# A change to a kernel

A Trainium2 kernel in raw Bass. Each change is traced through the code before it is run; then its result is given, and at the end why.

## The inputs

From the reference program:

~~~python
kernel_name = 'mk_macaron_d1_jaxref_r8_382a0a'
~~~

The reference program's inputs, by name, type and shape:

~~~text
L0_attn_x: float32 [1, 1024, 256]
L0_attn_Wq: float32 [256, 256]
L0_attn_Wk: float32 [256, 64]
L0_attn_Wv: float32 [256, 64]
L0_attn_Wo: float32 [256, 256]
L0_attn_bo: float32 [256]
L0_ffn_router_weight: float32 [8, 256]
L0_ffn_e_score_correction_bias: float32 [8]
L0_ffn_gate_w: float32 [8, 176, 256]
L0_ffn_up_w: float32 [8, 176, 256]
L0_ffn_down_w: float32 [8, 256, 176]
L0_ffn_shared_gate_w: float32 [352, 256]
L0_ffn_shared_up_w: float32 [352, 256]
L0_ffn_shared_down_w: float32 [256, 352]
~~~

## The kernel

This version passes the check below. Parts that the changes do not touch are left out, as marked.

~~~python
from contextlib import ExitStack
import concourse.bass as bass
from concourse import mybir
F32 = mybir.dt.float32
F32R = mybir.dt.float32r
BF16 = mybir.dt.bfloat16
I32 = mybir.dt.int32
ALU = mybir.AluOpType
ACT = mybir.ActivationFunctionType
AX_X = mybir.AxisListType.X
P = 128
T = 1024
TT = T // P
H = 256
HC = H // P
E = 8
NG = 4
I_MOE = 176
I_SHARED = 352
SH_BLOCKS = -(-I_SHARED // P)
RT_BLOCKS = E * I_MOE // P
BLOCKS = SH_BLOCKS + RT_BLOCKS
HALF = 512
STEPS = 2 * BLOCKS
LAST = BLOCKS - 2
GU = 4 * P
WB = GU + H
SCALE = 2.5
EPS = 1e-5
HEADS = 16
KV = 4
QG = HEADS // KV
D = 16
UNITS = TT * KV
QK_SCALE = 0.25
NEG = -1e30
GR = 2 * D
C_WQ = 0
C_WK = C_WQ + HC * QG * P
C_WV = C_WK + HC * P
C_WO = C_WV + HC * KV * D
C_RW = C_WO + QG * H
C_END = C_RW + HC * E
def macaron_kernel(nc, x_in, w_blocks, w_small, row_kind, router_bias, out_bias, out):
    with ExitStack() as ctx:
        def sb(name, shape, dt=F32, stack=ctx):
            return stack.enter_context(nc.sbuf_tensor(name, shape, dt))
        def sem(name):
            return ctx.enter_context(nc.semaphore(name))
        psum = ctx.enter_context(nc.psum_tensor("psum", [P, 8, 512], F32))
        bank = [psum[:, i, :] for i in range(8)]
        x = sb("x", [P, TT, H])
        xh = sb("xh", [P, HC, T], F32R)
# ... lines 54 to 61 left out
        zeros = sb("zeros", [P, 512], BF16)
# ... lines 63 to 66 left out
        kinds = sb("kinds", [P, 2])
        rbias = sb("rbias", [P, E])
        obias = sb("obias", [P, H])
        bst = sb("bst", [P, TT, 6])
        mv = sb("mv", [P, TT, 2])
        ve = sb("ve", [P, TT])
        lnv = sb("lnv", [P, TT])
        rs = sb("rs", [P, TT])
        nt = sb("nt", [P, 2, TT])
# ... lines 76 to 87 left out
            qs = sb("qs", [P, QG, T], F32R, attn_stack)
            qh = sb("qh", [P, 2, HALF], F32R, attn_stack)
            qb = sb("qb", [P, 2, HALF], F32, attn_stack)
# ... lines 91 to 95 left out
            vf = sb("vf", [P, TT + 1, KV, D], F32, attn_stack)
            vd = sb("vd", [P, TT, KV, D], F32, attn_stack)
            vc = sb("vc", [P, TT + 1, KV, GR], F32R, attn_stack)
            vdc = sb("vdc", [P, TT, KV, GR], F32R, attn_stack)
# ... lines 100 to 114 left out
        cw_dram = nc.dram_tensor("cw_dram", (TT * E, P), F32, kind="Internal").ap()
        s_x = [sem(f"s_x{k}") for k in range(2)]
        s_w = [sem(f"s_w{k}") for k in range(3)]
        s_small = sem("s_small")
        s_router = sem("s_router")
        s_rh = sem("s_rh")
        s_rl = sem("s_rl")
        s_const = sem("s_const")
        s_pool = sem("s_pool")
        s_ah = sem("s_ah")
        s_al = sem("s_al")
        s_dve = sem("s_dve")
        s_ve = sem("s_ve")
        s_ln = sem("s_ln")
        s_rs = sem("s_rs")
        s_xn = sem("s_xn")
        s_xt = sem("s_xt")
        s_xh = sem("s_xh")
        s_xl = sem("s_xl")
        s_lp = sem("s_lp")
# ... lines 135 to 153 left out
        s_down = sem("s_down")
        s_fin = sem("s_fin")
        s_xb = sem("s_xb")
        s_kp = sem("s_kp")
        s_kh = sem("s_kh")
        s_kl = sem("s_kl")
        s_vp = sem("s_vp")
        s_v = sem("s_v")
        s_qp = sem("s_qp")
        s_qh = sem("s_qh")
        s_qb = sem("s_qb")
        s_qs = sem("s_qs")
        s_pads = sem("s_pads")
        s_ring = [sem(f"s_ring{k}") for k in range(2)]
        s_qk = sem("s_qk")
        s_sel = sem("s_sel")
        s_nm = sem("s_nm")
        s_exp = sem("s_exp")
# ... lines 172 to 175 left out
        s_vz = sem("s_vz")
        s_vd = sem("s_vd")
        s_vch = sem("s_vch")
        s_vcl = sem("s_vcl")
        s_vr = [sem(f"s_vr{k}") for k in range(2)]
# ... lines 181 to 191 left out
        PAIRS = TT // 2
        block = ctx.enter_context(nc.Block())
        def small_part(k):
            return slice(k * C_RW // 3, (k + 1) * C_RW // 3)
# ... lines 196 to 199 left out
        def diagonal(v, k):
            return v[:, k, :].rearrange("p (g n) -> p g n", g=KV)[:, :, 0:GR]
# ... lines 202 to 209 left out
        def stage_of(b):
            return (b > 0) + (b > 4)
        N_CWB = [sum(len(expert_runs(b)) for b in range(RT_BLOCKS) if stage_of(b) == k) for k in range(3)]
        @block.sync
        def _(sp):
            x_tiles = x_in.rearrange("a (t p) h -> p (a t) h", p=P)
            sp.dma_start(x[:, 0:4, :], x_tiles[:, 0:4, :]).then_inc(s_x[0], 16)
            sp.dma_start(wraw[:, 0, :], w_blocks[:, 0, :]).then_inc(s_w[0], 16)
            sp.dma_start(x[:, 4:8, :], x_tiles[:, 4:8, :]).then_inc(s_x[1], 16)
            sp.dma_start(wraw[:, 1, :], w_blocks[:, 1, :]).then_inc(s_w[1], 16)
            sp.dma_start(wsm[:, C_RW:C_END], w_small[:, C_RW:C_END]).then_inc(s_router, 16)
            sp.dma_start(kinds[:], row_kind).then_inc(s_const, 16)
            sp.dma_start(rbias[:], router_bias.partition_broadcast(P)).then_inc(s_const, 16)
            sp.dma_start(obias[:], out_bias.partition_broadcast(P)).then_inc(s_const, 16)
            sp.dma_start(wsm[:, 0:C_RW], w_small[:, 0:C_RW]).then_inc(s_small, 16)
            for b in range(2, BLOCKS, 3):
                sp.dma_start(wraw[:, b:b + 3, :], w_blocks[:, b:b + 3, :]).then_inc(s_w[2], 16)
            def combine_weights(f):
                sp.wait_ge(s_cwc, f + 1)
                sp.dma_start(cw_dram, cwt[:]).then_inc(s_cwd, 16)
                sp.wait_ge(s_cwd, 16 * (f + 1))
                rows = cw_dram.rearrange("(e t) p -> e (t p)", e=E)
                for b in range(RT_BLOCKS):
                    if f == 0 and b == RT_BLOCKS - 3:
                        sp.wait_ge(s_al, 3)
                    for at, n, e in expert_runs(b):
                        sp.dma_start(cwb[at:at + n, b + 1, :], rows[e, :].partition_broadcast(n)).then_inc(s_cwb[stage_of(b)], 16)
            def to_places(i, k, first=False):
                if not first:
                    sp.wait_ge(s_qs, 2 * QG)
                    sp.wait_ge(s_kl, 2)
                    sp.wait_ge(s_qk, 4 * i - 4)
                alone = isinstance(i, int) and i == 0
                a = P if alone else 0
                w = slice(0, P) if alone else bass.ds(i * P - P, 2 * P)
                sp.dma_start(qring[:, k, :].rearrange("p (h q) -> p h q", h=QG).bitcast(F32), qs[:, :, bass.ds(i * P, P)].bitcast(F32)).then_inc(s_ring[k], 16)
                sp.dma_start(khring[:, k, a:2 * P].bitcast(F32), kh[:, w].bitcast(F32)).then_inc(s_ring[k], 16)
                sp.dma_start(klring[:, k, a:2 * P].bitcast(F32), kl[:, w].bitcast(F32)).then_inc(s_ring[k], 16)
                if not first:
                    sp.wait_ge(s_vcl, 4)
                    sp.wait_ge(s_av, 4 * i - 4)
                for dst, src in ((vprev, vc), (vdiff, vdc)):
                    v = src[:, bass.ds(i, 1), :, :].rearrange("p a g w -> p (a g) w")
                    sp.dma_start(diagonal(dst, k).bitcast(F32), v.bitcast(F32)).then_inc(s_vr[k], 16)
            combine_weights(0)
            sp.wait_ge(s_qs, QG)
            sp.wait_ge(s_kl, 1)
            sp.wait_ge(s_vcl, 2)
            to_places(0, 0, True)
            to_places(1, 1, True)
            with sp.Fori(1, TT // 2) as j:
                for k in range(2):
                    to_places(2 * j + k, k)
            combine_weights(1)
            out_tiles = out.rearrange("a (t p) h -> p (a t) h", p=P)
            for b in range(PAIRS):
                sp.wait_ge(s_fin, PAIRS + b + 1)
                sp.dma_start(out_tiles[:, 2 * b:2 * b + 2, :], x[:, 2 * b:2 * b + 2, :]).then_inc(s_out, 16)
            sp.wait_ge(s_out, 16 * PAIRS)
        @block.gpsimd
        def _(pool):
            pool.memset(ident[:], 0.0).then_inc(s_pool, 1)
            pool.memset(zeros[:], 0.0)
            pool.memset(negs[:, 0:P], 1.0 / 32)
            pool.memset(negs[:, P:2 * P], NEG)
            pool.memset(tie4[:], 1.0).then_inc(s_pool, 1)
            pool.memset(tie8[:], 1.0).then_inc(s_pool, 1)
            pool.wait_ge(s_pool, 3)
            pool.affine_select(out=ident[:], in_=ident[:], compare_op=ALU.not_equal, fill=1.0, base=0,
# ... lines 279 to 301 left out
            def low_parts(f):
                n = BLOCKS * f + 1
                low_gate_up(2, 0, n + 2)
                with pool.Fori(1, LAST // 2) as j:
                    for k in range(2):
                        low_gate_up(2 * j + k + 1, 1 - k, n + 2 * j + k + 1)
                        low_down(2 * j + k, k, n + 2 * j + k)
                low_gate_up(LAST + 1, 1, n + LAST + 1)
                low_down(LAST, 0, n + LAST)
                low_down(LAST + 1, 1, n + LAST + 1)
# ... lines 312 to 321 left out
            pool.memset(vf[:, 0, :, :], 0.0)
            pool.memset(vc[:, 0, :, :].bitcast(F32), 0.0).then_inc(s_vz, 1)
            pool.wait_ge(s_vz, 1)
            for h in range(2):
                a, z = h * TT // 2, (h + 1) * TT // 2
                pool.wait_ge(s_v, h + 1)
                pool.tensor_tensor(vd[:, a:z], vf[:, a + 1:z + 1, :, :], vf[:, a:z, :, :], ALU.subtract).then_inc(s_vd, 1)
                pool.wait_ge(s_vch, 2 * h + 1)
                pool.tensor_tensor(vc[:, a + 1:z + 1, :, D:GR], vf[:, a + 1:z + 1, :, :],
                                   vc[:, a + 1:z + 1, :, 0:D].bitcast(F32), ALU.subtract).then_inc(s_vcl, 1)
                pool.wait_ge(s_vch, 2 * h + 2)
                pool.tensor_tensor(vdc[:, a:z, :, D:GR], vd[:, a:z], vdc[:, a:z, :, 0:D].bitcast(F32),
                                   ALU.subtract).then_inc(s_vcl, 1)
# ... lines 335 to 346 left out
            def heads_low(i):
# ... lines 348 to 350 left out
                pool.tensor_tensor(ol[:], att[:], oh[:].bitcast(F32), ALU.subtract).then_inc(s_ol, 1)
                xs = x[:, i, :] if isinstance(i, int) else x[:, bass.ds(i, 1), :].rearrange("p a n -> p (a n)")
                pool.tensor_tensor(xs, xs, obias[:], ALU.add).then_inc(s_xb, 1)
            def unit_pair(j, first=False):
                for k in range(8):
# ... lines 356 to 359 left out
                    own_tile(j, k, first)
            unit_pair(0, True)
            with pool.Fori(1, TT // 2) as j:
                unit_pair(j)
            heads_low(TT - 1)
            low_parts(1)
        @block.scalar
        def _(act):
            def prep(p):
                if p:
                    act.preload_act_table_set("natural_log_exp_and_others")
                for h in range(2):
                    ts = slice(h * TT // 2, (h + 1) * TT // 2)
                    act.wait_ge(s_ve, 2 * p + h + 1)
                    act.activation(lnv[:, ts], ve[:, ts], ACT.Ln).then_inc(s_ln, 1)
                    act.wait_ge(s_ln, 4 * p + 2 * h + 1)
                    act.activation(rs[:, ts], lnv[:, ts], ACT.Exp, scale=-0.5).then_inc(s_ln, 1)
                    if p == 0 and h == 0:
                        first_blocks(0, 0)
                    for b in (2 * h, 2 * h + 1):
                        act.wait_ge(s_xt, PAIRS * p + b + 1)
                        act.activation(xh[:, :, 2 * P * b:2 * P * (b + 1)],
                                       bank[b].rearrange("p (c n) -> p c n", c=HC), ACT.Copy).then_inc(s_xh, 1)
            def high_gate_up(b, r, last):
                if last is not None:
                    act.wait_ge(s_u, last + 1)
                act.activation(wh[:, r, 0:GU], block_cols(b, 0, GU), ACT.Copy).then_inc(s_guh, 1)
            def high_down(b, r, last):
                if last is not None:
                    act.wait_ge(s_down, last + 1)
                act.activation(wh[:, r, GU:WB], block_cols(b, GU, WB), ACT.Copy).then_inc(s_dwh, 1)
            def half_step(f, j, k, first=False, last=False):
                s = STEPS * f + 4 * j + k
                act.wait_ge(s_g, s + 1)
                if not first:
                    act.wait_ge(s_hl, s - 3)
                act.activation(act_h[:, k, :], bank[4 + 2 * (k % 2)], ACT.Silu).then_inc(s_silu, 1)
                if first:
                    if k == 3:
                        high_gate_up(2, 0, s - 1)
                elif last:
                    if k == 0:
                        high_gate_up(LAST + 1, 1, s - 1)
                elif k % 2 == 0:
                    high_gate_up(2 * j + k // 2 + 1, (k // 2 + 1) % 2, s - 1)
                act.wait_ge(s_h, s + 1)
                if not first:
                    act.wait_ge(s_down, s - 3)
                act.activation(hh[:, k, :], act_h[:, k, :], ACT.Copy).then_inc(s_hh, 1)
                if last:
                    if k < 2:
                        high_down(LAST + k, k, s - 2)
                elif k % 2 == 0 and not first:
                    high_down(2 * j + k // 2, k // 2, s - 2)
            def first_blocks(f, b):
                if f == 0:
                    act.wait_ge(s_w[b], 16)
                high_gate_up(b, b, STEPS * f - 2 + b if f else None)
                high_down(b, b, STEPS * f - 2 + b if f else None)
            def ffn(f):
                def split_small(k):
                    if f == 0:
                        act.activation(ah[:, small_part(k)], wsm[:, small_part(k)], ACT.Copy).then_inc(s_ah, 1)
                half_step(f, 0, 0, first=True)
                if f == 0:
                    act.wait_ge(s_small, 16)
                split_small(0)
                half_step(f, 0, 1, first=True)
                split_small(1)
                act.wait_ge(s_logit, f + 1)
                act.activation(r8[:, 0, :], r8[:, 1, :], ACT.Exp, scale=-1.0).then_inc(s_er, 1)
                half_step(f, 0, 2, first=True)
                split_small(2)
                if f == 0:
                    act.wait_ge(s_w[2], 16 * 4)
                half_step(f, 0, 3, first=True)
                half_step(f, 1, 0)
                act.wait_ge(s_cwt, f + 1)
                act.activation(cwt[:], bank[7][0:TT * E, 0:P], ACT.Copy).then_inc(s_cwc, 1)
                for k in range(1, 4):
                    half_step(f, 1, k)
                with act.Fori(2, LAST // 2) as j:
                    for k in range(4):
                        half_step(f, j, k)
                for k in range(4):
                    half_step(f, LAST // 2, k, last=True)
            act.preload_act_table_set("natural_log_exp_and_others")
            prep(0)
            first_blocks(0, 1)
            act.wait_ge(s_router, 16)
            act.activation(rw[:, :, 0, :], wsm[:, C_RW:C_END].rearrange("p (c e) -> p c e", c=HC), ACT.Copy).then_inc(s_rh, 1)
            ffn(0)
            prep(1)
            for h in range(2):
                a, z = h * TT // 2, (h + 1) * TT // 2
                act.wait_ge(s_kp, h + 1)
                act.activation(kh[:, HALF * h:HALF * (h + 1)], bank[4], ACT.Copy).then_inc(s_kh, 1)
                act.wait_ge(s_v, h + 1)
                act.activation(vc[:, a + 1:z + 1, :, 0:D], vf[:, a + 1:z + 1, :, :], ACT.Copy).then_inc(s_vch, 1)
                act.wait_ge(s_vd, h + 1)
                act.activation(vdc[:, a:z, :, 0:D], vd[:, a:z], ACT.Copy).then_inc(s_vch, 1)
                for g in range(QG):
                    n = QG * h + g
                    act.wait_ge(s_qp, n + 1)
                    if n >= 2:
                        act.wait_ge(s_qs, n - 1)
                    b = bank[5 + g % 2]
                    act.activation(qh[:, n % 2, :], b, ACT.Copy, scale=QK_SCALE)
                    act.activation(qb[:, n % 2, :], b, ACT.Copy, scale=kinds[:, 0:1]).then_inc(s_qb, 1)
            for b in range(2):
                first_blocks(1, b)
            def unit(j, k, first=False):
                u = 8 * j + k
                s = k % 2
                if not (first and k == 0):
                    probs_high(u - 1, 1 - s, first and k < 3)
                if k in (1, 5) and not (first and k == 1):
                    inverse_sums(2 * j + (-1 if k == 1 else 0))
                act.wait_ge(s_nm, u + 1)
                if not (first and k < 2):
                    act.wait_ge(s_pt, u - 1)
                if k % 4 == 0 and not first:
                    act.wait_ge(s_rexp, 2 * j + k // 4 - 1)
                for h in range(QG):
                    lo = (h % 2) * 2 * P
                    i = act.activation(prob[:, s, h * P:(h + 1) * P], bank[2 * s + h // 2][:, lo:lo + P],
                                       ACT.Exp, bias=nmax[:, s, h:h + 1], accum_out=psums[:, k // 4, k % 4, h:h + 1])
                i.then_inc(s_exp, 1)
                if k in (2, 6) and not (first and k == 2):
                    heads_high(2 * j + (-1 if k == 2 else 0))
            def probs_high(u, s, first):
                act.wait_ge(s_pt, u + 1)
                if not first:
                    act.wait_ge(s_av, u - 1)
                act.activation(pall[:, s, 0, :], bank[4], ACT.Copy).then_inc(s_pah, 1)
            def inverse_sums(i):
                act.wait_ge(s_rt, i + 1)
                if not (isinstance(i, int) and i == 0):
                    act.wait_ge(s_att, i)
                act.activation(rden[:], bank[7], ACT.Copy).then_inc(s_rden, 1)
            def heads_high(i):
                act.wait_ge(s_att, i + 1)
                if not (isinstance(i, int) and i == 0):
                    act.wait_ge(s_wo, i)
                act.activation(oh[:], att[:], ACT.Copy).then_inc(s_oh, 1)
            for k in range(8):
                unit(0, k, True)
            with act.Fori(1, TT // 2) as j:
                for k in range(8):
                    unit(j, k)
            probs_high(UNITS - 1, 1, False)
            inverse_sums(TT - 1)
            heads_high(TT - 1)
            prep(2)
            ffn(1)
        @block.tensor
        def _(pe):
            def prep(p, h):
                if p == 0:
                    pe.wait_ge(s_pool, 6)
                for b in (2 * h, 2 * h + 1):
                    pe.wait_ge(s_xn, PAIRS * p + b + 1)
                    for c in range(HC):
                        for t in range(2):
                            at = (2 * c + t) * P
                            i = pe.transpose(bank[b][:, at:at + P], xn[:, 2 * b + t, c * P:(c + 1) * P], ident[:])
                    i.then_inc(s_xt, 1)
            def product(dst, left, right, n_left=None, first=True):
                pairs = [(0, 0), (0, 1), (1, 0)]
                chunks = len(left[0])
                for c in range(chunks):
                    for n, (a, b) in enumerate(pairs):
                        i = pe.matmul(dst, left[a][c], right[b][c], start=first and c == 0 and n == 0,
                                      stop=c == chunks - 1 and n == 2, skip_group_check=not first)
                return i
            def cols(w, at, n):
                return [w[:, at + c * n:at + (c + 1) * n] for c in range(HC)]
            def gate_up(f, j, k, t, r, first=False):
                s = STEPS * f + 4 * j + k
                if first:
                    pe.wait_ge(s_xl, PAIRS * 2 * f + 2 * t + 2)
                pe.wait_ge(s_gul, BLOCKS * f + 2 * j + r + 1)
                if not (first and k < 2):
# ... lines 543 to 547 left out
            def down(f, j, k, t, r):
                pe.wait_ge(s_dwl, BLOCKS * f + 2 * j + r + 1)
                pe.wait_ge(s_hl, STEPS * f + 4 * j + k + 1)
                for tt in range(4):
                    tile_ = 4 * t + tt
                    dst = bank[tile_ // 2][:, (tile_ % 2) * H:(tile_ % 2 + 1) * H]
                    left = [[v[:, k, tt * P:(tt + 1) * P]] for v in (hh, hl)]
                    right = [[w[:, r, GU:WB]] for w in (wh, wl)]
                    i = product(dst, left, right, first=False)
                i.then_inc(s_down, 1)
            def open_sums(banks):
                for b in banks:
                    pe.matmul(bank[b], zeros[:, 0:P], zeros[:], start=True, stop=False, skip_group_check=True)
# ... lines 561 to 567 left out
            def ffn(f):
                gate_up(f, 0, 0, 0, 0, True)
                prep(2 * f, 1)
                gate_up(f, 0, 1, 0, 1, True)
                if f == 0:
                    pe.wait_ge(s_rl, 1)
                pe.wait_ge(s_xl, PAIRS * (2 * f + 1))
                logits()
                open_sums((0, 1))
                down(f, 0, 0, 0, 0)
                gate_up(f, 0, 2, 1, 0, True)
                down(f, 0, 1, 0, 1)
                gate_up(f, 0, 3, 1, 1, True)
                pe.wait_ge(s_logit, f + 1)
                open_sums((2, 3))
                gate_up(f, 1, 0, 0, 0)
                down(f, 0, 2, 1, 0)
                pe.wait_ge(s_h, STEPS * f + 4)
                pe.wait_ge(s_cw, f + 1)
                pe.transpose(bank[7][0:TT * E, 0:P], r8[:, 6, :], ident[:]).then_inc(s_cwt, 1)
                pe.wait_ge(s_cwc, f + 1)
                gate_up(f, 1, 1, 1, 0)
                down(f, 0, 3, 1, 1)
                def rest_of_pair(j):
                    gate_up(f, j, 2, 0, 1)
                    down(f, j, 0, 0, 0)
                    gate_up(f, j, 3, 1, 1)
                    down(f, j, 1, 1, 0)
                with pe.Fori(1, LAST // 2 - 1) as j:
                    rest_of_pair(j)
                    gate_up(f, j + 1, 0, 0, 0)
                    down(f, j, 2, 0, 1)
                    gate_up(f, j + 1, 1, 1, 0)
                    down(f, j, 3, 1, 1)
                z = LAST // 2
                rest_of_pair(z - 1)
                gate_up(f, z, 0, 0, 0)
                down(f, z - 1, 2, 0, 1)
                gate_up(f, z, 1, 0, 1)
                down(f, z - 1, 3, 1, 1)
                gate_up(f, z, 2, 1, 0)
                down(f, z, 0, 0, 0)
                down(f, z, 1, 0, 1)
                gate_up(f, z, 3, 1, 1)
                down(f, z, 2, 1, 0)
                down(f, z, 3, 1, 1)
            parts = lambda at, n: [cols(w, at, n) for w in (ah, al)]
            xs = lambda a, z: [[v[:, c, a:z] for c in range(HC)] for v in (xh, xl)]
            prep(0, 0)
            ffn(0)
            prep(1, 0)
            prep(1, 1)
            for h in range(2):
                pe.wait_ge(s_xl, PAIRS + 2 * h + 2)
                if h:
                    pe.wait_ge(s_kl, h)
                product(bank[4], parts(C_WK, P), xs(HALF * h, HALF * (h + 1))).then_inc(s_kp, 1)
                if h:
                    pe.wait_ge(s_v, h)
                for t in range(TT // 2):
                    at = HALF * h + t * P
                    i = product(bank[7][:, t * KV * D:(t + 1) * KV * D], xs(at, at + P), parts(C_WV, KV * D))
                i.then_inc(s_vp, 1)
                for g in range(QG):
                    n = QG * h + g
                    if n >= 2:
                        pe.wait_ge(s_qb, n - 1)
                    left = [[w[:, C_WQ + (c * QG + g) * P:C_WQ + (c * QG + g + 1) * P] for c in range(HC)] for w in (ah, al)]
                    product(bank[5 + g % 2], left, xs(HALF * h, HALF * (h + 1))).then_inc(s_qp, 1)
            def scores(j, k, first):
                u, s, g, r = 8 * j + k, k % 2, k % 4, k // 4
                if g == 0:
                    pe.wait_ge(s_ring[r], 48 * (j + 1))
                if not (first and k < 2):
                    pe.wait_ge(s_exp, u - 1)
                rows = slice(32 * g, 32 * (g + 1))
                for h in range(QG):
                    q = qring[rows, r, h * P:(h + 1) * P]
                    lo = (h % 2) * 2 * P
                    b = bank[2 * s + h // 2]
                    if first and r == 0:
                        pe.matmul(b[:, lo:lo + P], negs[rows, 0:P], negs[rows, P:2 * P], start=True, stop=True)
                        a, z = P, 2 * P
                    else:
                        a, z = 0, 2 * P
                    pe.matmul(b[:, lo + a:lo + z], q, khring[rows, r, a:z], start=True, stop=False)
                    i = pe.matmul(b[:, lo + a:lo + z], q, klring[rows, r, a:z], start=False, stop=True)
                i.then_inc(s_qk, 1)
# ... lines 656 to 662 left out
            def values(j, g, s, r, first=False):
                i = 2 * j + r
                pe.wait_ge(s_pm, 4 * i + g + 1)
                if g == 0:
                    pe.wait_ge(s_vr[r], 32 * (j + 1))
                    if not first:
                        pe.wait_ge(s_att, i)
                cs = slice(g * P, (g + 1) * P)
                for w in range(2):
                    o = g == 0 and w == 0
                    pe.matmul(bank[6], vprev[:, r, cs], pall[:, s, w, :], start=o, stop=False, skip_group_check=True)
                for w in range(2):
                    m = pe.matmul(bank[6], vdiff[:, r, cs], pcur[:, s, w, :], start=False, stop=g == KV - 1 and w == 1, skip_group_check=True)
                m.then_inc(s_av, 1)
# ... lines 677 to 683 left out
            def project(i):
                pe.wait_ge(s_ol, i + 1)
                if not (isinstance(i, int) and i == 0):
                    pe.wait_ge(s_x2, i)
                left = [[v[:, h * P:(h + 1) * P] for h in range(QG)] for v in (oh, ol)]
                right = [[w[:, C_WO + h * H:C_WO + (h + 1) * H] for h in range(QG)] for w in (ah, al)]
                product(bank[5][:, 0:H], left, right).then_inc(s_wo, 1)
            def step(j, k, first=False):
                if k in (5, 1) and not (first and k == 1):
                    turn_sums(2 * j + (0 if k == 5 else -1))
                scores(j, k, first)
                if not (first and k == 0):
                    turn(8 * j + k - 1, (k + 1) % 2, first and k == 1)
                if not (first and k < 2):
                    values(j + (k - 2) // 8, (k - 2) % 4, k % 2, ((k - 2) // 4) % 2, first and k < 6)
                if k in (0, 4) and not (first):
                    project(2 * j + (-1 if k == 4 else -2))
            pe.wait_ge(s_qb, 2 * QG)
            for k in range(8):
                step(0, k, True)
            with pe.Fori(1, TT // 2) as j:
                for k in range(8):
                    step(j, k)
            turn(UNITS - 1, 1)
            values(TT // 2 - 1, 2, 0, 1)
            project(TT - 2)
            values(TT // 2 - 1, 3, 1, 1)
            turn_sums(TT - 1)
            project(TT - 1)
            prep(2, 0)
            ffn(1)
        @block.vector
        def _(dve):
            links = [0]
            def link(i):
                links[0] += 1
                i.then_inc(s_dve, 1)
                dve.wait_ge(s_dve, links[0])
            def stats(p, h):
                tiles = range(h * TT // 2, (h + 1) * TT // 2)
                ts = slice(tiles[0], tiles[-1] + 1)
                for t in tiles:
                    i = dve.bn_stats(bst[:, t, :], x[:, t, :])
                link(i)
                for t in tiles:
                    i = dve.bn_aggr(mv[:, t, :], bst[:, t, :])
                link(i)
                dve.tensor_scalar(ve[:, ts], mv[:, ts, 1], EPS, None, ALU.add).then_inc(s_ve, 1)
            def norm(p, h):
                tiles = range(h * TT // 2, (h + 1) * TT // 2)
                ts = slice(tiles[0], tiles[-1] + 1)
                dve.wait_ge(s_ln, 4 * p + 2 * h + 2)
                link(dve.tensor_tensor(nt[:, 0, ts], ve[:, ts], rs[:, ts], ALU.mult))
                link(dve.tensor_tensor(nt[:, 1, ts], nt[:, 0, ts], rs[:, ts], ALU.mult))
                link(dve.tensor_scalar(nt[:, 0, ts], nt[:, 1, ts], -0.5, 1.5, ALU.mult, ALU.add))
                link(dve.tensor_tensor(rs[:, ts], rs[:, ts], nt[:, 0, ts], ALU.mult))
                for b in (2 * h, 2 * h + 1):
                    for t in (2 * b, 2 * b + 1):
                        i = dve.tensor_scalar(xn[:, t, :], x[:, t, :], mv[:, t, 0:1], rs[:, t:t + 1],
                                              ALU.subtract, ALU.mult)
                    i.then_inc(s_xn, 1)
            def lows(p, h):
                for b in (2 * h, 2 * h + 1):
                    dve.wait_ge(s_xh, PAIRS * p + b + 1)
                    cs = slice(2 * P * b, 2 * P * (b + 1))
                    dve.tensor_tensor(xl[:, :, cs], bank[b].rearrange("p (c n) -> p c n", c=HC),
                                      xh[:, :, cs].bitcast(F32), ALU.subtract).then_inc(s_xl, 1)
            def route_scores(f):
                dve.wait_ge(s_lp, f + 1)
                lg = bank[3][:, 0:2 * TT * E].rearrange("p (t a e) -> p t a e", a=2, e=E)
                link(dve.tensor_copy(v3(r8[:, 0, :], E), lg[:, :, 0, :]))
                dve.tensor_tensor(v3(r8[:, 1, :], E), lg[:, :, 1, :], v3(r8[:, 0, :], E), ALU.add).then_inc(s_logit, 1)
            def rank(vals, n, tie, above, equal, dst):
                a = vals.unsqueeze(3).to_broadcast([P, TT, n, n])
# ... lines 758 to 767 left out
            def route_groups(f):
# ... lines 769 to 777 left out
                rank(v3(r4[:, 0, :], NG), NG, tie4, r16[:, 0, :], r16[:, 1, :], r4[:, 1, :])
                link(dve.tensor_scalar(r4[:, 2, :], r4[:, 1, :], 2.0, None, ALU.is_lt))
                gm = r4[:, 2, :].unsqueeze(2).to_broadcast([P, TT * NG, 2])
                link(dve.tensor_tensor(r8[:, 4, :].rearrange("p (g two) -> p g two", two=2), pairs, gm, ALU.mult))
            def route_experts(f):
                big = cwb[:, 3, :].rearrange("p (a n) -> p a n", a=2)
                rank(v3(r8[:, 4, :], E), E, tie8, big[:, 0, :], big[:, 1, :], r8[:, 5, :])
                link(dve.tensor_scalar(r8[:, 5, :], r8[:, 5, :], 2.0, None, ALU.is_lt))
                link(dve.tensor_tensor(r8[:, 5, :], r8[:, 5, :], r8[:, 2, :], ALU.mult))
                link(dve.tensor_reduce(r4[:, 3, 0:TT], v3(r8[:, 5, :], E), AX_X, ALU.add))
                link(dve.tensor_scalar(r4[:, 3, 0:TT], r4[:, 3, 0:TT], 1e-20, None, ALU.add))
                link(dve.reciprocal(r4[:, 3, TT:2 * TT], r4[:, 3, 0:TT]))
                link(dve.tensor_scalar(r4[:, 3, TT:2 * TT], r4[:, 3, TT:2 * TT], SCALE, None, ALU.mult))
                cw = r8[:, 6, :].rearrange("p (e t) -> p t e", e=E)
                dve.tensor_tensor(cw, v3(r8[:, 5, :], E), r4[:, 3, TT:2 * TT].unsqueeze(2).to_broadcast([P, TT, E]),
                                  ALU.mult).then_inc(s_cw, 1)
            def half_step(f, j, k, row=None):
                s = STEPS * f + 4 * j + k
                h = act_h[:, k, :]
                dve.wait_ge(s_silu, s + 1)
                if row is not None:
                    n = s + 1 - 4 * (f + 1)
                    dve.tensor_tensor(h, h, row, ALU.mult).then_inc(s_cwm, 1)
                    dve.wait_ge(s_cwm, n)
                dve.wait_ge(s_u, s + 1)
                dve.tensor_tensor(h, bank[5 + 2 * (k % 2)], h, ALU.mult).then_inc(s_h, 1)
                dve.wait_ge(s_hh, s + 1)
                dve.tensor_tensor(hl[:, k, :], h, hh[:, k, :].bitcast(F32), ALU.subtract).then_inc(s_hl, 1)
            def finish(f, h):
                dve.wait_ge(s_down, STEPS * (f + 1) - 2 + 2 * h)
                for b in (2 * h, 2 * h + 1):
                    xs = x[:, 2 * b:2 * b + 2, :].rearrange("p t h -> p (t h)")
                    i = dve.scalar_tensor_tensor(out=xs, in0=bank[b], scalar=0.5, in1=xs, op0=ALU.mult, op1=ALU.add)
                    i.then_inc(s_fin, 1)
            def ffn(f):
                def row_of(b, t):
                    if isinstance(b, int):
                        b = max(b - SH_BLOCKS + 1, 0)
                        return cwb[:, b, HALF * t:HALF * (t + 1)]
                    return cwb[:, bass.ds(b - SH_BLOCKS + 1, 1), HALF * t:HALF * (t + 1)].rearrange("p a n -> p (a n)")
                def pair(j):
                    for k in range(4):
                        half_step(f, j, k, row_of(2 * j + k // 2, k % 2))
                half_step(f, 0, 0)
                half_step(f, 0, 1)
                route_scores(f)
                route_groups(f)
                half_step(f, 0, 2)
                route_experts(f)
                half_step(f, 0, 3)
                dve.wait_ge(s_ones, f + 1)
                half_step(f, 1, 0, row_of(2, 0))
                half_step(f, 1, 1, row_of(2, 1))
                dve.wait_ge(s_cwb[0], 16 * N_CWB[0] * (f + 1))
                half_step(f, 1, 2, row_of(3, 0))
                half_step(f, 1, 3, row_of(3, 1))
                dve.wait_ge(s_cwb[1], 16 * N_CWB[1] * (f + 1))
                with dve.Fori(2, 4) as j:
                    pair(j)
                dve.wait_ge(s_cwb[2], 16 * N_CWB[2] * (f + 1))
                with dve.Fori(4, LAST // 2) as j:
                    pair(j)
                z = LAST // 2
                half_step(f, z, 0, row_of(LAST, 0))
                half_step(f, z, 1, row_of(LAST + 1, 0))
                half_step(f, z, 2, row_of(LAST, 1))
                finish(f, 0)
                half_step(f, z, 3, row_of(LAST + 1, 1))
                if f == 0:
                    dve.wait_ge(s_fin, PAIRS * f + 2)
                    stats(1, 0)
                    norm(1, 0)
                finish(f, 1)
                dve.wait_ge(s_fin, PAIRS * (f + 1))
            dve.wait_ge(s_x[0], 16)
            stats(0, 0)
            norm(0, 0)
            dve.wait_ge(s_x[1], 16)
            stats(0, 1)
            lows(0, 0)
            norm(0, 1)
            lows(0, 1)
            ffn(0)
            stats(1, 1)
            lows(1, 0)
            norm(1, 1)
            lows(1, 1)
            for h in range(2):
                cs = slice(HALF * h, HALF * (h + 1))
                dve.wait_ge(s_kh, h + 1)
                dve.tensor_tensor(kl[:, cs], bank[4], kh[:, cs].bitcast(F32), ALU.subtract).then_inc(s_kl, 1)
                dve.wait_ge(s_vp, h + 1)
                dve.tensor_copy(vf[:, 1 + h * TT // 2:1 + (h + 1) * TT // 2, :, :],
                                bank[7][:, 0:TT // 2 * KV * D].rearrange("p (t g d) -> p t g d", t=TT // 2, g=KV)).then_inc(s_v, 1)
                for n in range(QG * h, QG * (h + 1)):
                    dve.wait_ge(s_qb, n + 1)
                    dve.scalar_tensor_tensor(out=qs[:, n % QG, cs],
                                             in0=qh[:, n % 2, :].bitcast(F32), scalar=kinds[:, 1:2], in1=qb[:, n % 2, :],
                                             op0=ALU.mult, op1=ALU.add).then_inc(s_qs, 1)
            def pick_max(j, k):
                u, s = 8 * j + k, k % 2
                dve.wait_ge(s_qk, u + 1)
                dve.memset(idle[:], 0.0)
                v = psum[:, 2 * s:2 * s + 2, :].rearrange("p b (h w k) -> p (b h) w k", h=2, w=2)
                dve.copy_predicated(v[:, :, 0, :], sel_q[:].bitcast(I32), v[:, :, 1, :]).then_inc(s_sel, 1)
                dve.wait_ge(s_sel, u + 1)
                dve.tensor_reduce(nmax[:, s, :], v[:, :, 0, :], AX_X, ALU.max, negate=True).then_inc(s_nm, 1)
            def probs_low(u, s):
                dve.wait_ge(s_pah, u + 1)
# ... lines 887 to 895 left out
            def normalise(i):
# ... lines 897 to 899 left out
                dve.wait_ge(s_rden, i + 1)
                dve.tensor_tensor(att[:], bank[6], rden[:], ALU.mult).then_inc(s_att, 1)
            def add_heads(i):
                dve.wait_ge(s_wo, i + 1)
                dve.wait_ge(s_xb, i + 1)
                xs = x[:, i, :] if isinstance(i, int) else x[:, bass.ds(i, 1), :].rearrange("p a n -> p (a n)")
                dve.tensor_tensor(xs, bank[5][:, 0:H], xs, ALU.add).then_inc(s_x2, 1)
            def step(j, k, first=False):
                pick_max(j, k)
                if not (first and k == 0):
                    probs_low(8 * j + k - 1, (k + 1) % 2)
                if k == 4:
                    invert_sums(2 * j, 0)
                if k == 0 and not first:
                    invert_sums(2 * j - 1, 1)
                if k == 5:
                    normalise(2 * j)
                if k == 1 and not first:
                    normalise(2 * j - 1)
                if k in (0, 4) and not first:
                    add_heads(2 * j + (-1 if k == 4 else -2))
            dve.wait_ge(s_pads, 2)
            for k in range(8):
                step(0, k, True)
            with dve.Fori(1, TT // 2) as j:
                for k in range(8):
                    step(j, k)
            probs_low(UNITS - 1, 1)
            invert_sums(TT - 1, 1)
            add_heads(TT - 2)
            normalise(TT - 1)
            add_heads(TT - 1)
            dve.wait_ge(s_x2, TT)
            dve.memset(cwb[:, 0, :], 1.0).then_inc(s_ones, 1)
            stats(2, 0)
            norm(2, 0)
            stats(2, 1)
            lows(2, 0)
            norm(2, 1)
            lows(2, 1)
            ffn(1)
def _lay_out(np, a):
    def hidden_rows(shared, routed):
        pad = np.zeros((SH_BLOCKS * P - I_SHARED, H), np.float32)
        rows = np.concatenate([shared, pad, routed.reshape(E * I_MOE, H)])
        return rows.reshape(BLOCKS, P, H)
    gate = hidden_rows(a["L0_ffn_shared_gate_w"], a["L0_ffn_gate_w"]).reshape(BLOCKS, P, HC, P)
    up = hidden_rows(a["L0_ffn_shared_up_w"], a["L0_ffn_up_w"]).reshape(BLOCKS, P, HC, P)
    down = hidden_rows(a["L0_ffn_shared_down_w"].T, a["L0_ffn_down_w"].transpose(0, 2, 1))
    to_cols = lambda w: w.transpose(3, 0, 2, 1).reshape(P, BLOCKS, HC * P)
    blocks = np.concatenate([to_cols(gate), to_cols(up), down.transpose(1, 0, 2)], axis=2)
    wq = a["L0_attn_Wq"].reshape(HC, P, KV, QG, 1, D)
    wq = np.concatenate([wq, wq], axis=4).transpose(1, 0, 3, 2, 4, 5).reshape(P, HC * QG * P)
    wk = a["L0_attn_Wk"].reshape(HC, P, KV, 1, D)
# ... lines 954 to 959 left out
    kinds = np.zeros((P // (2 * D), 2, D, 2), np.float32)
# ... lines 961 to 967 left out
def kernel(**inputs):
# ... lines 969 to 974 left out
    args = [nc.dram_tensor(k, v.shape, _mybir.dt.from_np(v.dtype), kind="ExternalInput").ap() for k, v in arrays.items()]
    out = nc.dram_tensor("out_dram", (1, T, H), F32, kind="ExternalOutput").ap()
# ... lines 977 to 979 left out
~~~

## The check

Each version is built for the chip and then run in the instruction-level simulator with its race detector on. The run must end, and the outputs must be finite and agree with the reference within bounds. A version can fail by a data race, a semaphore race, a deadlock, NaN or inf, wrong values, a read of memory that it has not written, or a refusal by the build. The simulator fills memory that was never written with NaN and refuses most reads of bytes that still belong to an earlier tile.

## Change 1, to the kernel above

~~~diff
--- before.py
+++ after.py
@@ -22,6 +22,7 @@
 BLOCKS = SH_BLOCKS + RT_BLOCKS
 HALF = 512
 STEPS = 2 * BLOCKS
+WARM = 18
 LAST = BLOCKS - 2
 GU = 4 * P
 WB = GU + H
@@ -121,6 +122,7 @@
         s_rl = sem("s_rl")
         s_const = sem("s_const")
         s_pool = sem("s_pool")
+        s_zeros = sem("s_zeros")
         s_ah = sem("s_ah")
         s_al = sem("s_al")
         s_dve = sem("s_dve")
@@ -162,6 +164,7 @@
         s_qp = sem("s_qp")
         s_qh = sem("s_qh")
         s_qb = sem("s_qb")
+        s_qd = sem("s_qd")
         s_qs = sem("s_qs")
         s_pads = sem("s_pads")
         s_ring = [sem(f"s_ring{k}") for k in range(2)]
@@ -269,7 +272,7 @@
         @block.gpsimd
         def _(pool):
             pool.memset(ident[:], 0.0).then_inc(s_pool, 1)
-            pool.memset(zeros[:], 0.0)
+            pool.memset(zeros[:], 0.0).then_inc(s_zeros, 1)
             pool.memset(negs[:, 0:P], 1.0 / 32)
             pool.memset(negs[:, P:2 * P], NEG)
             pool.memset(tie4[:], 1.0).then_inc(s_pool, 1)
@@ -365,21 +368,17 @@
             low_parts(1)
         @block.scalar
         def _(act):
-            def prep(p):
-                if p:
-                    act.preload_act_table_set("natural_log_exp_and_others")
-                for h in range(2):
-                    ts = slice(h * TT // 2, (h + 1) * TT // 2)
-                    act.wait_ge(s_ve, 2 * p + h + 1)
-                    act.activation(lnv[:, ts], ve[:, ts], ACT.Ln).then_inc(s_ln, 1)
-                    act.wait_ge(s_ln, 4 * p + 2 * h + 1)
-                    act.activation(rs[:, ts], lnv[:, ts], ACT.Exp, scale=-0.5).then_inc(s_ln, 1)
-                    if p == 0 and h == 0:
-                        first_blocks(0, 0)
-                    for b in (2 * h, 2 * h + 1):
-                        act.wait_ge(s_xt, PAIRS * p + b + 1)
-                        act.activation(xh[:, :, 2 * P * b:2 * P * (b + 1)],
-                                       bank[b].rearrange("p (c n) -> p c n", c=HC), ACT.Copy).then_inc(s_xh, 1)
+            def inv_std(p, h):
+                ts = slice(h * TT // 2, (h + 1) * TT // 2)
+                act.wait_ge(s_ve, 2 * p + h + 1)
+                act.activation(lnv[:, ts], ve[:, ts], ACT.Ln).then_inc(s_ln, 1)
+                act.wait_ge(s_ln, 4 * p + 2 * h + 1)
+                act.activation(rs[:, ts], lnv[:, ts], ACT.Exp, scale=-0.5).then_inc(s_ln, 1)
+            def highs(p, h):
+                for b in (2 * h, 2 * h + 1):
+                    act.wait_ge(s_xt, PAIRS * p + b + 1)
+                    act.activation(xh[:, :, 2 * P * b:2 * P * (b + 1)],
+                                   bank[b].rearrange("p (c n) -> p c n", c=HC), ACT.Copy).then_inc(s_xh, 1)
             def high_gate_up(b, r, last):
                 if last is not None:
                     act.wait_ge(s_u, last + 1)
@@ -402,6 +401,8 @@
                         high_gate_up(LAST + 1, 1, s - 1)
                 elif k % 2 == 0:
                     high_gate_up(2 * j + k // 2 + 1, (k // 2 + 1) % 2, s - 1)
+                if last and k == 3 and f == 0:
+                    act.preload_act_table_set("natural_log_exp_and_others")
                 act.wait_ge(s_h, s + 1)
                 if not first:
                     act.wait_ge(s_down, s - 3)
@@ -444,28 +445,35 @@
                 for k in range(4):
                     half_step(f, LAST // 2, k, last=True)
             act.preload_act_table_set("natural_log_exp_and_others")
-            prep(0)
-            first_blocks(0, 1)
+            for h in range(2):
+                inv_std(0, h)
+                first_blocks(0, h)
+                highs(0, h)
             act.wait_ge(s_router, 16)
             act.activation(rw[:, :, 0, :], wsm[:, C_RW:C_END].rearrange("p (c e) -> p c e", c=HC), ACT.Copy).then_inc(s_rh, 1)
             ffn(0)
-            prep(1)
+            inv_std(1, 0)
             for h in range(2):
                 a, z = h * TT // 2, (h + 1) * TT // 2
+                highs(1, h)
+                if h == 0:
+                    inv_std(1, 1)
                 act.wait_ge(s_kp, h + 1)
                 act.activation(kh[:, HALF * h:HALF * (h + 1)], bank[4], ACT.Copy).then_inc(s_kh, 1)
-                act.wait_ge(s_v, h + 1)
-                act.activation(vc[:, a + 1:z + 1, :, 0:D], vf[:, a + 1:z + 1, :, :], ACT.Copy).then_inc(s_vch, 1)
-                act.wait_ge(s_vd, h + 1)
-                act.activation(vdc[:, a:z, :, 0:D], vd[:, a:z], ACT.Copy).then_inc(s_vch, 1)
                 for g in range(QG):
                     n = QG * h + g
                     act.wait_ge(s_qp, n + 1)
                     if n >= 2:
                         act.wait_ge(s_qs, n - 1)
-                    b = bank[5 + g % 2]
-                    act.activation(qh[:, n % 2, :], b, ACT.Copy, scale=QK_SCALE)
-                    act.activation(qb[:, n % 2, :], b, ACT.Copy, scale=kinds[:, 0:1]).then_inc(s_qb, 1)
+                    act.activation(qh[:, n % 2, :], bank[5 + g % 2], ACT.Copy, scale=QK_SCALE).then_inc(s_qh, 1)
+                    if g % 2 == 0:
+                        act.activation(qb[:, 0, :], bank[5], ACT.Copy, scale=kinds[:, 0:1]).then_inc(s_qb, 1)
+                    if g == 1:
+                        act.wait_ge(s_v, h + 1)
+                        act.activation(vc[:, a + 1:z + 1, :, 0:D], vf[:, a + 1:z + 1, :, :], ACT.Copy).then_inc(s_vch, 1)
+                    if g == 2:
+                        act.wait_ge(s_vd, h + 1)
+                        act.activation(vdc[:, a:z, :, 0:D], vd[:, a:z], ACT.Copy).then_inc(s_vch, 1)
             for b in range(2):
                 first_blocks(1, b)
             def unit(j, k, first=False):
@@ -510,7 +518,9 @@
             probs_high(UNITS - 1, 1, False)
             inverse_sums(TT - 1)
             heads_high(TT - 1)
-            prep(2)
+            for h in range(2):
+                inv_std(2, h)
+                highs(2, h)
             ffn(1)
         @block.tensor
         def _(pe):
@@ -613,11 +623,13 @@
                 down(f, z, 3, 1, 1)
             parts = lambda at, n: [cols(w, at, n) for w in (ah, al)]
             xs = lambda a, z: [[v[:, c, a:z] for c in range(HC)] for v in (xh, xl)]
+            pe.wait_ge(s_zeros, 1)
+            for n in range(WARM):
+                pe.matmul(bank[7], zeros[:, 0:P], zeros[:], start=True, stop=True)
             prep(0, 0)
             ffn(0)
-            prep(1, 0)
-            prep(1, 1)
             for h in range(2):
+                prep(1, h)
                 pe.wait_ge(s_xl, PAIRS + 2 * h + 2)
                 if h:
                     pe.wait_ge(s_kl, h)
@@ -631,7 +643,7 @@
                 for g in range(QG):
                     n = QG * h + g
                     if n >= 2:
-                        pe.wait_ge(s_qb, n - 1)
+                        pe.wait_ge(s_qs, n - 1)
                     left = [[w[:, C_WQ + (c * QG + g) * P:C_WQ + (c * QG + g + 1) * P] for c in range(HC)] for w in (ah, al)]
                     product(bank[5 + g % 2], left, xs(HALF * h, HALF * (h + 1))).then_inc(s_qp, 1)
             def scores(j, k, first):
@@ -698,8 +710,10 @@
                     values(j + (k - 2) // 8, (k - 2) % 4, k % 2, ((k - 2) // 4) % 2, first and k < 6)
                 if k in (0, 4) and not (first):
                     project(2 * j + (-1 if k == 4 else -2))
-            pe.wait_ge(s_qb, 2 * QG)
             for k in range(8):
+                if k == 1:
+                    pe.wait_ge(s_kl, 2)
+                    pe.wait_ge(s_qs, 2 * QG)
                 step(0, k, True)
             with pe.Fori(1, TT // 2) as j:
                 for k in range(8):
@@ -719,12 +733,13 @@
                 links[0] += 1
                 i.then_inc(s_dve, 1)
                 dve.wait_ge(s_dve, links[0])
-            def stats(p, h):
+            def bn(h):
+                for t in range(h * TT // 2, (h + 1) * TT // 2):
+                    i = dve.bn_stats(bst[:, t, :], x[:, t, :])
+                link(i)
+            def variance(h):
                 tiles = range(h * TT // 2, (h + 1) * TT // 2)
                 ts = slice(tiles[0], tiles[-1] + 1)
-                for t in tiles:
-                    i = dve.bn_stats(bst[:, t, :], x[:, t, :])
-                link(i)
                 for t in tiles:
                     i = dve.bn_aggr(mv[:, t, :], bst[:, t, :])
                 link(i)
@@ -733,10 +748,11 @@
                 tiles = range(h * TT // 2, (h + 1) * TT // 2)
                 ts = slice(tiles[0], tiles[-1] + 1)
                 dve.wait_ge(s_ln, 4 * p + 2 * h + 2)
-                link(dve.tensor_tensor(nt[:, 0, ts], ve[:, ts], rs[:, ts], ALU.mult))
+                link(dve.scalar_tensor_tensor(out=nt[:, 0, ts], in0=ve[:, ts], scalar=-0.5, in1=rs[:, ts],
+                                              op0=ALU.mult, op1=ALU.mult))
                 link(dve.tensor_tensor(nt[:, 1, ts], nt[:, 0, ts], rs[:, ts], ALU.mult))
-                link(dve.tensor_scalar(nt[:, 0, ts], nt[:, 1, ts], -0.5, 1.5, ALU.mult, ALU.add))
-                link(dve.tensor_tensor(rs[:, ts], rs[:, ts], nt[:, 0, ts], ALU.mult))
+                link(dve.scalar_tensor_tensor(out=rs[:, ts], in0=nt[:, 1, ts], scalar=1.5, in1=rs[:, ts],
+                                              op0=ALU.add, op1=ALU.mult))
                 for b in (2 * h, 2 * h + 1):
                     for t in (2 * b, 2 * b + 1):
                         i = dve.tensor_scalar(xn[:, t, :], x[:, t, :], mv[:, t, 0:1], rs[:, t:t + 1],
@@ -791,7 +807,7 @@
                 cw = r8[:, 6, :].rearrange("p (e t) -> p t e", e=E)
                 dve.tensor_tensor(cw, v3(r8[:, 5, :], E), r4[:, 3, TT:2 * TT].unsqueeze(2).to_broadcast([P, TT, E]),
                                   ALU.mult).then_inc(s_cw, 1)
-            def half_step(f, j, k, row=None):
+            def half_step(f, j, k, row=None, meanwhile=None):
                 s = STEPS * f + 4 * j + k
                 h = act_h[:, k, :]
                 dve.wait_ge(s_silu, s + 1)
@@ -801,6 +817,8 @@
                     dve.wait_ge(s_cwm, n)
                 dve.wait_ge(s_u, s + 1)
                 dve.tensor_tensor(h, bank[5 + 2 * (k % 2)], h, ALU.mult).then_inc(s_h, 1)
+                if meanwhile:
+                    meanwhile()
                 dve.wait_ge(s_hh, s + 1)
                 dve.tensor_tensor(hl[:, k, :], h, hh[:, k, :].bitcast(F32), ALU.subtract).then_inc(s_hl, 1)
             def finish(f, h):
@@ -842,38 +860,56 @@
                 half_step(f, z, 1, row_of(LAST + 1, 0))
                 half_step(f, z, 2, row_of(LAST, 1))
                 finish(f, 0)
-                half_step(f, z, 3, row_of(LAST + 1, 1))
                 if f == 0:
-                    dve.wait_ge(s_fin, PAIRS * f + 2)
-                    stats(1, 0)
+                    dve.wait_ge(s_fin, 2)
+                    bn(0)
+                half_step(f, z, 3, row_of(LAST + 1, 1), (lambda: variance(0)) if f == 0 else None)
+                if f == 0:
                     norm(1, 0)
                 finish(f, 1)
-                dve.wait_ge(s_fin, PAIRS * (f + 1))
             dve.wait_ge(s_x[0], 16)
-            stats(0, 0)
+            bn(0)
+            variance(0)
             norm(0, 0)
             dve.wait_ge(s_x[1], 16)
-            stats(0, 1)
+            bn(1)
+            variance(1)
             lows(0, 0)
             norm(0, 1)
             lows(0, 1)
             ffn(0)
-            stats(1, 1)
-            lows(1, 0)
-            norm(1, 1)
-            lows(1, 1)
-            for h in range(2):
+            def keys_low(h):
                 cs = slice(HALF * h, HALF * (h + 1))
                 dve.wait_ge(s_kh, h + 1)
                 dve.tensor_tensor(kl[:, cs], bank[4], kh[:, cs].bitcast(F32), ALU.subtract).then_inc(s_kl, 1)
+            def take_values(h):
                 dve.wait_ge(s_vp, h + 1)
                 dve.tensor_copy(vf[:, 1 + h * TT // 2:1 + (h + 1) * TT // 2, :, :],
                                 bank[7][:, 0:TT // 2 * KV * D].rearrange("p (t g d) -> p t g d", t=TT // 2, g=KV)).then_inc(s_v, 1)
-                for n in range(QG * h, QG * (h + 1)):
-                    dve.wait_ge(s_qb, n + 1)
-                    dve.scalar_tensor_tensor(out=qs[:, n % QG, cs],
+            def both_parts(h):
+                for g in range(QG):
+                    n = QG * h + g
+                    dve.wait_ge(s_qh, n + 1)
+                    if g % 2:
+                        dve.tensor_scalar(qb[:, 1, :], bank[6], kinds[:, 0:1], None, ALU.mult).then_inc(s_qd, 1)
+                        dve.wait_ge(s_qd, n // 2 + 1)
+                    else:
+                        dve.wait_ge(s_qb, n // 2 + 1)
+                    dve.scalar_tensor_tensor(out=qs[:, g, HALF * h:HALF * (h + 1)],
                                              in0=qh[:, n % 2, :].bitcast(F32), scalar=kinds[:, 1:2], in1=qb[:, n % 2, :],
                                              op0=ALU.mult, op1=ALU.add).then_inc(s_qs, 1)
+            lows(1, 0)
+            dve.wait_ge(s_fin, PAIRS)
+            bn(1)
+            variance(1)
+            keys_low(0)
+            norm(1, 1)
+            take_values(0)
+            both_parts(0)
+            lows(1, 1)
+            keys_low(1)
+            take_values(1)
+            both_parts(1)
             def pick_max(j, k):
                 u, s = 8 * j + k, k % 2
                 dve.wait_ge(s_qk, u + 1)
@@ -931,9 +967,11 @@
             add_heads(TT - 1)
             dve.wait_ge(s_x2, TT)
             dve.memset(cwb[:, 0, :], 1.0).then_inc(s_ones, 1)
-            stats(2, 0)
+            bn(0)
+            variance(0)
             norm(2, 0)
-            stats(2, 1)
+            bn(1)
+            variance(1)
             lows(2, 0)
             norm(2, 1)
             lows(2, 1)
~~~

### Trace

1. Hunks in diff order.
 - WARM = 18; new semaphores s_zeros and s_qd.
 - Pool: `memset(zeros)` now increments s_zeros.
 - ACT: prep is split into inv_std and highs. A table preload moves into `half_step` (f 0, last, k 3). At the start, first_blocks(0,1) precedes highs(0,1). In the attention prelude, s_qh is incremented per n, qb is made on ACT for even g only, and vc and vdc move to g 1 and g 2. p=2 loses its preload.
 - PE: 18 warm matmuls into bank 7; prep(1,h) inside the h loop; q banks now wait on s_qs; `wait_ge(s_qb, 2*QG)` is replaced by s_kl 2 and s_qs 8 at k=1.
 - DVE: stats is split into bn and variance; norm is fused; `meanwhile` hook; bn(0) precedes the last half_step; `wait_ge(s_fin, PAIRS*(f+1))` is removed; the prelude is reordered, with odd qb on DVE.

2. Warm matmuls. `pe.wait_ge(s_zeros, 1)` follows a single increment by the memset, so zeros is written before it is read. Operands are bf16 [128,128] and [128,512], and the output is one full fp32 bank. Bank 7 has no reader yet, and its next writer is PE itself. MATMULs complete in program order according to the Trainium skill's TensorE page. s_pool still has its own increments, so its thresholds 3 and 6 do not move.

3. ACT at the start. Could first_blocks(0,1) before highs(0,1) form a cycle? It waits only on `s_w[1]`, a DMA. highs(0,1) needs PE prep(0,1), which follows gate_up(0,0,0,0,0), needing s_xl 2 and s_gul 1. These come from highs(0,0) and first_blocks(0,0), already issued. No cycle in the printed lines; Pool's first_low_parts is not printed.

4. Preload. It comes after the final Silu of ffn(0). Remaining work before inv_std(1,0) is Copy, which every set holds. Attention uses Exp, Ln and Copy only, so p=2 still finds the set active, and the next Silu is in ffn(1). The build also places loads where needed.

5. bn(0) and meanwhile. finish(0,0) gives s_fin 1 and 2, and `dve.wait_ge(s_fin, 2)` precedes bn_stats on x tiles 0 to 3. half_step(z,3) increments s_h, then runs variance(0), giving s_ve 3. ACT needs only s_h for hh, so it proceeds to inv_std(1,0): s_ve 3, s_ln 5, then 6. norm(1,0) waits for 4+0+2 = 6. No wait of PE on down(z,3) depends on norm, so the following finish(0,1) gets s_down STEPS.

6. norm arithmetic. nt0 = -0.5·ve·rs; nt1 = nt0·rs; rs = (nt1+1.5)·rs. That equals rs·(1.5 − 0.5·ve·rs²), the old value. Each dependent pair has a link, and the link count is kept in Python outside any Fori. In-place rs is elementwise with identical patterns.

7. Removed s_fin wait. For p=1 the second half is covered by `dve.wait_ge(s_fin, PAIRS)` before bn(1). lows(1,0), issued before it, touches banks 0 and 1, xh and xl, not x. For f=1 SP waits on s_fin PAIRS+b+1 before each output.

8. Prelude, h=0. PE prep(1,0) needs s_xn 5 and 6 from norm(1,0), after finish(0,0) released banks 0 and 1. ACT highs(1,0) uses s_xt 5 and 6; DVE lows(1,0) gives s_xl 6; DVE then gives s_ve 4. ACT inv_std(1,1) waits for 4, giving s_ln 8. PE after s_xl 6 gives s_kp 1, then s_vp 1 and s_qp 1 and 2. ACT kh gives s_kh 1; DVE keys_low(0), then norm(1,1) on s_ln 8, then take_values(0).
 ACT g=0: qh0 (s_qh 1), qb0 (s_qb 1). g=1: qh1 (s_qh 2), then s_v 1 and vc. DVE reaches s_v without anything later on ACT. PE n=2 needs s_qs 1, made from s_qh 1 and s_qb 1. g=2: s_vd 1 from Pool, which needs only s_v 1; Pool then takes s_vch 1 and 2. n=3 needs s_qs 2. All increments exist earlier in each queue.

9. Prelude, h=1. PE prep(1,1) needs s_xn 7 and 8, already issued by DVE before both_parts(0). highs(1,1), lows(1,1), s_xl 8, s_kl 1, s_kp 2, s_v 1, s_vp 2 follow. n=4 needs s_qs 3, and n=7 needs s_qs 6. Thresholds: s_qb at n=0,2,4,6 is 1,2,3,4 with four increments; s_qd at n=1,3,5,7 is 1,2,3,4. No cycle appears.

10. Bank sharing of ACT and DVE. Bank 6: ACT's qh read completes into s_qh before DVE `tensor_scalar(qb[:, 1, :], bank[6]...)`. ACT next reads bank 6 at n+2, after s_qs. PE's rewrite at n=3 waits for s_qs 2, made after s_qd. Bank 5 is read by ACT alone, and s_qs n-1 for an even step implies its s_qb. Bank 4: kh, then kl after s_kh; the rewrite follows s_kl 1. Bank 7: rewrite follows s_v 1. Banks 2 and 3 for prep(1,1) follow finish(0,1) through norm(1,1).

11. Is qb[1] rewritten under its previous read? At n=3 DVE waits for s_qh 4, and ACT issued that qh after s_qs 2, which is completion of the n=1 read. The same chain holds at 5 and 7. qh slots and qb[0] are rewritten by ACT after s_qs n-1. The new tensor_scalar has one PSUM input, a [P,1] fp32 scalar and an fp32 SBUF output, which is legal. kinds was read by DVE before as well; its s_const wait lies in left-out lines.

12. PE attention start. scores(0,0) runs on banks 0 and 1, last read by lows(1,0), behind s_xl; the ring arrives at s_ring[0] 48. Before k=1, s_kl 2 frees bank 4, and s_qs 8 frees banks 5 and 6 and, since DVE's take_values(1) precedes it, bank 7. Banks 2 and 3 are freed by s_xl 8. turn first runs at k=1, values at k=2, turn_sums at k=5, all behind those waits.

13. Attention buffers may overlay FFN buffers (the stacks are partly left out). The first such new-order write, ACT kh, follows s_kp, behind s_xl 6, which follows DVE's wait on s_down STEPS. All FFN operand reads are done by then. Pool's waits before the vf and vc memsets are not printed. vc and vdc have the same Pool partner waits as earlier.

14. Weighing: no fault found. The riskiest new access is DVE reading bank 6 beside ACT; `dve.wait_ge(s_qh, n + 1)` and PE's `s_qs` wait close it. The forecast is a pass, with residual doubt on hidden Pool lines that might use s_qb or s_qh.

Verdict before the run: it passes the check (chance of passing: 87 in 100).

### Result

The version passed the check.

## Why change 1 passed

A near version failed with a data race:

~~~text
PsumBankConflict: PSUM bank conflict (core 0): DVE READ(psum) and the earlier Activation READ(psum) both use PSUM bank 6, partitions 0-31, and nothing orders them: the earlier instruction is Activation instruction #108 and engine DVE is only synchronized with Activation instructions through #107.
Prior Instruction I-727 : ACT Activation wait:S[s_qp]>=2 out=[dt.float32r@qh_set+512:[[1024, 128], [1, 512]]] in=[dt.float32@psum_set+3072:[[4096, 128], [1, 512]], 0, 0.25, 0] func=ActivationFunctionType.Copy  update:S[s_qh]++1
[cut]
~~~

From that version to this one:

~~~diff
--- before.py
+++ after.py
@@ -711,6 +711,8 @@
                 if k in (0, 4) and not (first):
                     project(2 * j + (-1 if k == 4 else -2))
-            pe.wait_ge(s_qb, 2 * QG)
             for k in range(8):
+                if k == 1:
+                    pe.wait_ge(s_kl, 2)
+                    pe.wait_ge(s_qs, 2 * QG)
                 step(0, k, True)
             with pe.Fori(1, TT // 2) as j:
@@ -888,11 +890,10 @@
                 for g in range(QG):
                     n = QG * h + g
+                    dve.wait_ge(s_qh, n + 1)
                     if g % 2:
-                        dve.wait_ge(s_qp, n + 1)
                         dve.tensor_scalar(qb[:, 1, :], bank[6], kinds[:, 0:1], None, ALU.mult).then_inc(s_qd, 1)
                         dve.wait_ge(s_qd, n // 2 + 1)
                     else:
                         dve.wait_ge(s_qb, n // 2 + 1)
-                    dve.wait_ge(s_qh, n + 1)
                     dve.scalar_tensor_tensor(out=qs[:, g, HALF * h:HALF * (h + 1)],
                                              in0=qh[:, n % 2, :].bitcast(F32), scalar=kinds[:, 1:2], in1=qb[:, n % 2, :],
~~~

The rule comes from the PSUM skill page and the message alike: ScalarE and VectorE must not access one bank and quadrant at the same time, reads against reads included. The change sets up such a pair. For odd `g`, ACT reads `bank[5 + g % 2]`, which is bank 6, into `qh`, and DVE reads `bank[6]` in the new `tensor_scalar` for `qb`.

In this version `dve.wait_ge(s_qh, n + 1)` stands before that read. The ACT read that signals `s_qh` has therefore finished before DVE begins. ACT's next bank 6 read, two steps later, and PE's rewrite both wait on `s_qs`, which follows `s_qd`.

The near version made DVE wait on `s_qp` before the read and on `s_qh` only after it. At n = 1 both engines were then released by the same `s_qp` value, 2. The message names that pair: I-727, `S[s_qp]>=2`, ACT reading `psum_set+3072` into `qh_set+512`, against a DVE read of bank 6. DVE was synchronized only through Activation #107, and the conflicting read was #108. The moved line removes exactly that overlap. The skill page reports ScalarE-read with VectorE-read raising `PSUM_COLLISION` on trn2; this pair was not run on a chip.

The trace in hindsight. The forecast was right, and step 10 decided it by naming bank 6 and `s_qh`. Step 8 contains one false phrase: Pool "needs only s_v 1" for `s_vd`. The printed Pool code also has `pool.wait_ge(s_vz, 1)`, met by its own earlier memset, so no cycle follows. Step 5 has another: "ACT needs only s_h for hh" omits `act.wait_ge(s_down, s - 3)`, here 24, which PE's `down(f, z - 1, 3, 1, 1)` meets ahead of `gate_up(f, z, 3, 1, 1)`, so the conclusion stands. The recounted thresholds hold: `s_ve` 3 and 4, `s_ln` 6 and 8, `s_xl` 6 and 8, `s_qb` and `s_qd` each 1 to 4. Steps 3, 11 and 13 leaned on left-out lines: Pool's early work, the `s_const` wait and the buffer overlays. The clean run settles those for the simulator, including the doubt about hidden Pool waits on `s_qb` or `s_qh`.

To carry over. When a read of a PSUM bank moves from ScalarE to VectorE while ScalarE still reads that bank and quadrant, check that one of the two engines waits for the other's read to complete, and that they do not both wait merely on the matmul that filled the bank.
